# A change to a kernel

A Trainium2 kernel in raw Bass. Each change is traced through the code before it is run; then its result is given, and at the end why.

## The inputs

From the reference program:

~~~python
kernel_name = 'mk_pixart_seq_d4_seqx_r8_3824c5'
~~~

The reference program's inputs, by name, type and shape:

~~~text
x: float32 [16, 256, 128]
cond_1024: float32 [16, 128]
ctx_1024: float32 [16, 1601, 128]
L0_xcond_W_mod: float32 [128, 768]
L0_xcond_b_mod: float32 [768]
L0_xcond_W_qkv: float32 [128, 384]
L0_xcond_b_qkv: float32 [384]
L0_xcond_W_proj: float32 [128, 128]
L0_xcond_b_proj: float32 [128]
L0_xcond_W_qc: float32 [128, 128]
L0_xcond_b_qc: float32 [128]
L0_xcond_W_kvc: float32 [128, 256]
L0_xcond_b_kvc: float32 [256]
L0_xcond_W_cproj: float32 [128, 128]
L0_xcond_b_cproj: float32 [128]
L0_xcond_W_mlp1: float32 [128, 512]
L0_xcond_b_mlp1: float32 [512]
L0_xcond_W_mlp2: float32 [512, 128]
L0_xcond_b_mlp2: float32 [128]
L1_xcond_ln_gamma: float32 [128]
L1_xcond_ln_beta: float32 [128]
L1_xcond_Wq: float32 [128, 128]
L1_xcond_Wk: float32 [128, 128]
L1_xcond_Wv: float32 [128, 128]
L1_xcond_router_W: float32 [384, 3]
L1_xcond_router_b: float32 [3]
L1_xcond_e_w1: float32 [3, 384, 256]
L1_xcond_e_b1: float32 [3, 256]
L1_xcond_e_w2: float32 [3, 256, 128]
L1_xcond_e_b2: float32 [3, 128]
L1_xcond_gate_w1: float32 [384, 128]
L1_xcond_gate_b1: float32 [128]
L1_xcond_gate_w2: float32 [128, 128]
L1_xcond_gate_b2: float32 [128]
L1_xcond_out_w: float32 [128, 128]
L1_xcond_out_b: float32 [128]
L2_xcond_Wq: float32 [128, 128]
L2_xcond_bq: float32 [128]
L2_xcond_Wkv: float32 [128, 256]
L2_xcond_bkv: float32 [256]
L2_xcond_Wp: float32 [128, 128]
L2_xcond_bp: float32 [128]
L2_xcond_Wss_q: float32 [128, 256]
L2_xcond_bss_q: float32 [256]
L2_xcond_Wss_kv: float32 [128, 256]
L2_xcond_bss_kv: float32 [256]
L3_xcond_adaln_w: float32 [128, 768]
L3_xcond_adaln_b: float32 [768]
L3_xcond_qkv_w: float32 [128, 384]
L3_xcond_qkv_b: float32 [384]
L3_xcond_sa_proj_w: float32 [128, 128]
L3_xcond_sa_proj_b: float32 [128]
L3_xcond_q_w: float32 [128, 128]
L3_xcond_q_b: float32 [128]
L3_xcond_kv_w: float32 [128, 256]
L3_xcond_kv_b: float32 [256]
L3_xcond_ca_proj_w: float32 [128, 128]
L3_xcond_ca_proj_b: float32 [128]
L3_xcond_fc1_w: float32 [128, 512]
L3_xcond_fc1_b: float32 [512]
L3_xcond_fc2_w: float32 [512, 128]
L3_xcond_fc2_b: float32 [128]
~~~

## The kernel

This version passes the check below. Parts that the changes do not touch are left out, as marked.

~~~python
from contextlib import ExitStack
from itertools import accumulate
import concourse.bass as bass
# ... lines 4 to 9 stand in the diff
AX = mybir.AxisListType
P = 128
B = 16
NQ = 256
QT = NQ // P
S = 1601
D = 128
H = 16
# ... lines 18 to 27 stand in the diff
MLP = 512
MC = MLP // P
GELU_SCALE, GELU_CUBE = 0.7978845608028654, 0.044715
def after(b, per, k):
    return b * per + k + 1
def wait(eng, sem, value):
    if isinstance(value, int) and value < 1:
        return
    eng.wait_ge(sem, value)
def wait_apart(eng, sem, value, met):
# ... lines 38 to 43 left out
class Semaphores:
    def __init__(self, nc):
        self.nc, self.taken = nc, []
    def __enter__(self):
        return self
    def __call__(self, name):
        self.taken.append(self.nc.alloc_semaphore(name))
# ... lines 51 to 58 left out
class Attention:
    def __init__(self, name, keys, x_src, x_dst, wq, wk, wv, wo, bq, bk, bv, bo, eps, ctx=None, ctx_ln=None,
                 q_cols=None, k_cols=None, gate=None, mlp=None, after=None):
        self.name, self.keys, self.x_src, self.x_dst = name, keys, x_src, x_dst
        self.wq, self.wk, self.wv, self.wo = wq, wk, wv, wo
        self.bq, self.bk, self.bv, self.bo = bq, bk, bv, bo
        self.eps = eps
        self.ctx = ctx
        self.ctx_ln = ctx_ln
        self.q_cols = q_cols
        self.k_cols = k_cols
        self.gate = gate
        self.mlp = mlp
        self.after = after
# ... lines 73 to 76 left out
    out, at = [], 0
# ... lines 78 to 82 left out
class Chain:
    def __init__(self, eng, sem, base):
        self.eng, self.sem, self.base, self.n = eng, sem, base, 0
# ... lines 86 to 107 left out
        link.join()
        link(eng.tensor_tensor(y, y, t, ALU.mult))
        link.join()
# ... lines 111 to 117 stand in the diff
    total, at, out = sum(weight), 0.0, []
    for it, w in zip(items, weight):
        out.append((lo + (hi - lo) * (at + 0.5 * w) / total, it))
        at += w
    return out
def max_units(keys):
# ... lines 124 to 130 stand in the diff
    def __init__(self, key, keys, items, lead):
        self.key, self.keys, self.items, self.lead = key, keys, items, lead
        self.kt = -(-keys // P)
        self.last = keys - (self.kt - 1) * P
        self.has_ctx = items[0][0].ctx is not None
        self.units = max_units(keys)
        self.nseg = sum(1 for segs in self.units for s in segs if s[0] == 0)
        self.groups = [(0, min(8, self.kt))] + ([(8, self.kt - 8)] if self.kt > 8 else [])
        def before(count):
            return [0] + list(accumulate(count(spec) for spec, _ in items))
        self.cols_to = before(lambda spec: 1 if spec.q_cols or spec.k_cols else 0)
        self.norm_to = before(lambda spec: 1 if spec.ctx_ln else 0)
        self.mlp_to = before(lambda spec: 1 if spec.mlp else 0)
        self.res_to = before(lambda spec: 1 + (1 if spec.gate is not None else 0) + (2 if spec.mlp else 0))
        self.lin_to = before(lambda spec: 2 if spec.gate is not None else 1)
PLACES_LAYER0 = {
    "c": {"o0": 0.0492, "cs": 0.0597, "o1": 0.0689, "kq": 0.0838, "ot": 0.0975, "proj": 0.1314, "v0": 0.1443,
          "st1": 0.1464, "ln2": 0.1524, "ca": 0.1897, "v1": 0.2734, "x2t": 0.274, "h": 0.3617, "ctx0": 0.4189,
          "tanh": 0.4634, "k0": 0.4655, "ldx": 0.4731, "ctx1": 0.5255, "ldc": 0.5355, "ln": 0.5961, "gm": 0.6386,
          "fc2": 0.7822, "xt": 0.8466, "lda": 0.8665, "k1": 0.888, "q": 0.9551, "ldr": 0.9557, "st2": 0.98,
          "Rt": (0.0335, 0.0383)},
    "z": {"o0": 0.1357, "o1": 0.2, "kq": 0.2689, "ln": 0.3229, "ot": 0.4104, "ldx": 0.4278, "proj": 0.4529, "st1": 0.4679,
          "v0": 0.6946, "xt": 0.7516, "k0": 0.8115, "ldr": 0.98, "lda": 0.98, "q": 0.98, "Rt": (0.9739, 0.1855)},
    "lead": 0.6089,
}
PLACES_LAYERS23 = {
    "c": {"kq": 0.0, "ln": 0.0131, "cs": 0.0316, "v0": 0.0441, "o0": 0.0515, "o1": 0.0537, "ot": 0.0689, "proj": 0.1281,
          "ca": 0.1616, "xt": 0.1932, "ln2": 0.1973, "v1": 0.2369, "st1": 0.2929, "q": 0.3211, "x2t": 0.3542, "h": 0.3645,
          "tanh": 0.4567, "ctx0": 0.5124, "ldx": 0.6187, "gm": 0.6707, "ctx1": 0.7038, "ldc": 0.7509, "fc2": 0.8115,
          "k0": 0.8271, "ldr": 0.8315, "k1": 0.889, "lda": 0.922, "st2": 0.9222, "Rt": (0.037, 0.0389)},
    "z": {"ln": 0.1012, "kq": 0.1471, "o0": 0.2, "o1": 0.2, "v0": 0.2511, "xt": 0.2788, "ldx": 0.4332, "lda": 0.6034,
          "ot": 0.7529, "proj": 0.7613, "q": 0.9575, "st1": 0.9607, "ldr": 0.98, "k0": 0.98, "Rt": (0.98, 0.1639)},
    "lead": 0.6052,
}
def body_plan(streams, late_x, places):
    marks = []
    macros = []
    for q in range(QUADS):
        for s in streams:
# ... lines 170 to 188 left out
    for s in streams:
# ... lines 190 to 200 left out
        for pos, (_, off, m) in placed:
            if m[2] == len(s.units) - 1 and m[1] in (3, 7):
                half = m[1] // 4
# ... lines 204 to 241 left out
    marks.sort(key=lambda m: m[0])
    return [t for _, t in marks]
def stage_list(streams, late_x, places):
    plan = body_plan(streams, late_x, places)
    first = min(-3 - s.lead for s in streams)
    last = max(len(s.items) - s.lead for s in streams)
    out = []
    for b in range(first, last + 1):
        for s, off, tok in plan:
            i = b + off + s.lead
            if 0 <= i < len(s.items):
                spec = s.items[i][0]
                if tok[0] in ("cs", "ca") and not spec.ctx_ln:
                    continue
                if tok[0] == "lda" and not (spec.q_cols or spec.k_cols):
                    continue
                if tok[0] == "st" and tok[1] != (1 if spec.mlp else 0):
                    continue
                if tok[0] in ("ln2", "x2t", "h", "tanh", "gm", "fc2") and not spec.mlp:
                    continue
                out.append((tok, s, i))
    return out
ACT_RING = ("S", "T", "xt", "q", "ctx", "k", "v", "Rt", "ot", "proj", "x2t", "h", "fc2")
PE_WORK = {"S": 0.23, "T": 0.23, "V": 0.52, "M": 0.23, "xt": 0.37, "q": 0.6, "ctx": (1.02, 0.63), "k": (1.9, 1.22), "v": (1.98, 1.31), "Rt": 0.25,
           "o": 0.6, "ot": 0.37, "proj": 0.64, "x2t": 0.43, "h": 1.92, "fc2": 1.98}
ACT_WORK = {"S": 1.03, "T": 1.03, "oev": 0.39, "xt": 0.39, "q": 0.94, "ctx": (1.02, 0.65), "k": (1.05, 0.7), "v": (1.03, 0.86), "Rt": 0.37,
            "ot": 0.48, "proj": 0.38, "x2t": 0.59, "h": 1.9, "fc2": 0.38, "tanh": 1.05}
DVE_WORK = {"M": 1.26, "Rn": 1.15, "ln": 1.0, "ln2": 1.0, "cs": 0.9, "ca": 2.2, "gm": 1.21, "o": 0.65}
SELF_WORK = 0.5
LATENCY, SLACK = 0.2, 0.25
MAX_LATE, MAX_EARLY = 2, 12
class Clocks:
    def __init__(self):
        self.pe = self.act = self.dve = 0.0
        self.a_free, self.d_free = [0.0] * RING_A, [0.0] * RING_D
    def work(self, table, s, tok):
        w = table.get(tok[0], 0.0)
        if tok[0] in ("ctx", "k", "v"):
            return (w[tok[1]] if s.has_ctx else SELF_WORK) if w else 0.0
        return w
    def banks_free(self):
        return max(self.d_free[-RING_D], self.d_free[1 - RING_D])
    def take(self, tok, s):
        k = tok[0]
        tail = k == "M" and s.units[tok[2]][0][2] < P
        if k in ACT_RING:
            self.pe = max(self.pe, self.a_free[-RING_A])
        if k == "M":
            self.pe = max(self.pe, self.banks_free())
        if k == "o":
            self.pe = max(self.pe, self.d_free[-RING_D])
        self.pe += self.work(PE_WORK, s, tok) * (0.4 if tail else 1.0)
        act, dve = self.work(ACT_WORK, s, tok), self.work(DVE_WORK, s, tok) * (0.45 if tail else 1.0)
        if act:
            self.act = (max(self.act, self.pe + LATENCY) if k != "tanh" else self.act) + act
            if k in ACT_RING:
                self.a_free.append(self.act)
        if dve:
            start = max(self.dve, self.pe + LATENCY) if k in ("M", "o") else self.dve
            self.dve = start + dve
            if k == "M":
                self.d_free += [start + dve / 2, self.dve]
            if k == "o":
                self.d_free.append(self.dve)
def merge_maxima(prog):
    clocks, out, late, used = Clocks(), [], [], set()
    def put(item):
        clocks.take(item[0], item[1])
        out.append(item)
    for n, item in enumerate(prog):
        if n in used:
            continue
        tok, s, i = item
        if tok[0] == "M":
            late.append(item)
        while late and (clocks.banks_free() <= clocks.pe + SLACK or len(late) > MAX_LATE or (tok[0] == "Rn" and any(m[1] is s for m in late))):
            put(late.pop(0))
        if tok[0] == "M":
            continue
        if tok[0] in ("S", "T", "V", "k", "v", "h", "fc2", "ctx", "q") and not late and clocks.banks_free() <= clocks.pe + SLACK:
            for m in range(n + 1, min(len(prog), n + 1 + MAX_EARLY)):
                if m not in used and prog[m][0][0] in ("M", "kq", "Rn"):
                    if prog[m][0][0] == "M" and prog[m][0][1:] != (0, 0):
                        used.add(m)
                        put(prog[m])
                    break
        put(item)
    return out
def attention_phase(nc, nm, streams, cols_d, rows_d, ident_d, late_x, fill_late, places):
    PROG = merge_maxima(stage_list(streams, late_x, places))
    na, nd, ns, nv, no, out_before, values_before = {}, {}, {}, {}, {}, {}, {}
    for tok, s, i in PROG:
        if tok[0] in ACT_RING:
            na[tok, s.key, i] = len(na)
        if tok[0] == "M":
# ... lines 337 to 340 left out
        if tok[0] in ("S", "T"):
# ... lines 342 to 356 left out
        tok, key, i = unit
        return nv[("V", tok[1], 2 * tok[2] + 1 if tok[0] == "S" else last_keys[key]), key, i]
    def a_done(tok, s, i):
        return na[tok, s.key, i] + 1
    def last_score(s, i):
        return a_done(("T", QUADS - 1) if s.last < P else ("S", QUADS - 1, s.kt // 2 - 1, 1), s, i)
    with Semaphores(nc) as sems, ExitStack() as ctx:
        def sb(name, shape, dt=F32):
            return ctx.enter_context(nc.sbuf_tensor(f"{nm}_{name}", shape, dt))
        def sem(name):
            return sems(f"{nm}_{name}")
        aunit = [ctx.enter_context(nc.psum_tensor(f"{nm}_aunit{i}", [P, 1024], F32)) for i in range(RING_A)]
        dbank = [ctx.enter_context(nc.psum_tensor(f"{nm}_dbank{i}", [P, 512], F32)) for i in range(RING_D)]
        obank = ctx.enter_context(nc.psum_tensor(f"{nm}_obank", [P, 512], F32))
        NC = cols_d.shape[2]
        ident, one = sb("ident", [P, P]), sb("one", [1, 1])
        mhalf = sb("mhalf", [P, 16])
        probs = [sb(f"probs{i}", [P, 2, 2, NQ]) for i in range(RING_P)]
        raw, raw_row, row = (probs[i][:].rearrange("p a i (b d) -> p (a i b) d", d=D) for i in range(3))
# ... lines 376 to 382 left out
            w.bq, w.bk, w.bv = (sb(f"{m}_{n}", [P, 1]) for n in ("bq", "bk", "bv"))
# ... lines 384 to 387 left out
        for s in streams:
            m = s.key
            s.xin, s.xres = sb(f"{m}_xin", [P, QT, D]), sb(f"{m}_xres", [P, QT, D])
            s.acols, s.gate = sb(f"{m}_acols", [P, NC]), sb(f"{m}_gate", [P, D])
# ... lines 392 to 407 stand in the diff
            if s.has_ctx:
                s.cin, s.srct = sb(f"{m}_cin", [P, s.kt, D]), sb(f"{m}_srct", [P, s.keys])
# ... lines 410 to 419 left out
            s.filled, s.zeroed = sem(f"{m}_filled"), sem(f"{m}_zeroed")
            s.fills = 6 if s.last == P else 10
# ... lines 422 to 431 stand in the diff
            s.ln2_st, s.ln2_p, s.x_ln2 = sem(f"{m}_ln2_stats"), sem(f"{m}_ln2_small"), sem(f"{m}_x_ln2")
            s.g_p, s.g_e, s.g_h = sem(f"{m}_g_p"), sem(f"{m}_g_e"), sem(f"{m}_g_h")
            s.d_lin2, s.d_x2, s.x_out = sem(f"{m}_d_lin2"), sem(f"{m}_d_x2"), sem(f"{m}_x_out")
        consts, ones_set, biases = sem("consts"), sem("ones_set"), sem("biases")
        a_full, a_free = sem("act_ring_full"), sem("act_ring_free")
        d_full, d_free = sem("dve_ring_full"), sem("dve_ring_free")
        pv, o_ev = sem("values_done"), sem("out_moved")
        by_key = {s.key: s for s in streams}
        block = ctx.enter_context(nc.Block())
        N_CONSTS = 1 + sum(8 + (4 if spec.mlp else 0) for spec in specs)
        @block.sync
        def _(sp):
            def const(dst, src, slow=False):
                sp.dma_start(dst, src, allow_slow_non_contiguous=slow).then_inc(consts, 16)
            def col(v):
# ... lines 447 to 463 left out
            for tok, s, i in PROG:
                k, (spec, n), w = tok[0], s.items[i], i % 2
                if k == "ldx":
                    if spec.after:
                        key, first = spec.after
# ... lines 469 to 471 left out
                elif k == "lda":
                    if i:
                        sp.wait_ge(a_free, a_done(("xt",), s, i - 1))
                        if s.has_ctx:
                            sp.wait_ge(a_free, a_done(("ctx", len(s.groups) - 1), s, i - 1))
                    sp.dma_start(s.acols[:], cols_d[n]).then_inc(s.a_cols, 16)
                elif k == "ldc":
                    if i:
                        sp.wait_ge(a_full, a_done(("ctx", len(s.groups) - 1), s, i - 1))
                    src, kt = spec.ctx[n], s.kt
                    sp.dma_start(s.cin[:, 0:kt - 1, :], src[0:(kt - 1) * P, :].rearrange("(t p) d -> p t d", p=P)).then_inc(s.c_in, 16)
                    sp.dma_start(s.cin[0:s.last, kt - 1, :], src[(kt - 1) * P:s.keys, :]).then_inc(s.c_in, 16)
                elif k == "kq":
                    sp.wait_ge(s.filled, s.fills)
# ... lines 486 to 506 stand in the diff
                    sp.dma_start(s.xres[:], spec.x_src[n].rearrange("(t p) d -> p t d", p=P)).then_inc(s.x_res, 16)
                    if spec.gate is not None:
# ... lines 509 to 523 left out
        def _(dve):
            def fill(s):
# ... lines 526 to 532 left out
                if s.last < P:
                    dve.wait_ge(s.zeroed, 2)
                    for i in range(2):
                        dve.memset(s.vaug[i][SET_ROWS:s.last, full], 1.0).then_inc(s.filled, 1)
# ... lines 537 to 541 left out
                    fill(s)
            dve.memset(one[:], 1.0)
            dve.wait_ge(consts, 16 * N_CONSTS)
# ... lines 545 to 559 stand in the diff
                dve.tensor_copy(spec.w.bq[:], dbank[0][:, 2 * j:2 * j + 1])
                ins = dve.tensor_copy(spec.w.bk[:], dbank[0][:, 2 * j + 1:2 * j + 2])
            ins.then_inc(biases, 1)
            dve.wait_ge(biases, 3)
            for tok, s, i in PROG:
                k, (spec, n) = tok[0], s.items[i]
                if k == "M":
                    _, p, u = tok
                    segs = s.units[u]
                    cnt, width = len(segs), segs[0][2]
                    first = sum(1 for v in s.units[:u] for g in v if g[0] == segs[0][0])
                    for par in range(2):
                        N = nd[tok, s.key, i, par]
# ... lines 573 to 579 stand in the diff
                    dve.wait_ge(d_free, nd[("M", 4 * half + 3, len(s.units) - 1), s.key, i, 1] + 1)
# ... lines 581 to 593 stand in the diff
                    for t in range(QT):
                        dve.bn_stats(s.stats[:, t, :], s.xin[:, t, :]).then_inc(s.ln_st, 1)
                    dve.wait_ge(s.ln_st, 2 * QT * i + QT)
# ... lines 597 to 639 left out
        def _(act):
            act.wait_ge(consts, 16 * N_CONSTS)
            act.wait_ge(biases, 3)
            for tok, s, i in PROG:
# ... lines 644 to 656 left out
                elif k == "oev":
                    q = tok[1]
                    half = streams.index(s)
# ... lines 660 to 663 left out
                elif k == "xt":
                    act.wait_ge(a_full, N + 1)
                    if i:
                        act.wait_ge(a_full, a_done(("q",) if s.has_ctx else ("v", 0), s, i - 1))
                    if spec.q_cols:
                        act.wait_ge(s.a_cols, 16 * (s.cols_to[i] + 1))
                        act.activation(s.xmt[:], src[:, 0:NQ], ACT.Identity, bias=column(s.acols, spec.q_cols[1]),
                                       scale=column(s.acols, spec.q_cols[0])).then_inc(a_free, 1)
                    else:
# ... lines 673 to 681 stand in the diff
                    act.wait_ge(a_full, N + 1)
                    if i and tok[1] == 0:
                        act.wait_ge(a_full, a_done(("v", len(s.groups) - 1), s, i - 1))
                    dst = s.srct[:, t0 * P:t0 * P + width]
                    if spec.k_cols:
                        act.wait_ge(s.a_cols, 16 * (s.cols_to[i] + 1))
                        act.activation(dst, src[:, 0:width], ACT.Identity, bias=column(s.acols, spec.k_cols[1]),
                                       scale=column(s.acols, spec.k_cols[0])).then_inc(a_free, 1)
                    else:
                        act.activation(dst, src[:, 0:width], ACT.Identity).then_inc(a_free, 1)
                elif k == "k":
                    t0, cnt = s.groups[tok[1]]
# ... lines 694 to 701 stand in the diff
                    if i == 0 and tok[1] == 0:
                        act.wait_ge(s.filled, s.fills)
                    if i >= 2 and tok[1] == 0:
                        act.wait_ge(pv, nv[("V", QUADS - 1, s.kt - 1), s.key, i - 2] + 1)
                    full = cnt if t0 + cnt < s.kt or s.last == P else cnt - 1
                    part = src[:].rearrange("p (t h d) -> p t h d", t=8, d=HD)
                    ins = act.activation(s.vaug[i % 2][:, t0:t0 + full, :, 0:HD], part[:, 0:full], ACT.Identity)
                    if full < cnt:
                        ins = act.activation(s.vaug[i % 2][0:s.last, s.kt - 1, :, 0:HD], part[0:s.last, full], ACT.Identity)
                    ins.then_inc(a_free, 1)
# ... lines 712 to 719 stand in the diff
                        act.wait_ge(a_full, a_done(("proj",), s, i - 1))
                    act.activation(s.ont[:], src[:, 0:NQ], ACT.Identity, bias=w.bv[:]).then_inc(a_free, 1)
                elif k == "proj":
                    act.wait_ge(a_full, N + 1)
                    wait(act, s.d_x1, i)
                    act.activation(s.x1a[:].rearrange("p t d -> p (t d)"), src[:, 0:NQ], ACT.Identity).then_inc(a_free, 1)
                elif k == "x2t":
                    act.wait_ge(a_full, N + 1)
# ... lines 728 to 744 left out
        def _(pool):
# ... lines 746 to 753 left out
            for tok, s, i in PROG:
# ... lines 755 to 767 left out
                elif k == "ca":
                    j = s.norm_to[i]
                    pool.wait_ge(s.c_st, 2 * s.kt * (j + 1))
# ... lines 771 to 773 left out
                    pool.tensor_tensor(s.cs_y[:], s.cs_v[:], mhalf[:, 0:s.kt], ALU.pow).then_inc(s.c_p, 1)
                    pool.wait_ge(s.c_p, 3 * j + 3)
                    for t in range(s.kt):
                        rows = s.last if t == s.kt - 1 else P
                        pool.tensor_scalar(s.cin[0:rows, t, :], s.cin[0:rows, t, :], s.cs_m[0:rows, t:t + 1], s.cs_y[0:rows, t:t + 1],
# ... lines 779 to 805 stand in the diff
                    pool.tensor_tensor(s.x1a[:], s.x1a[:], w.bo_rows[:].unsqueeze(1).to_broadcast([P, QT, D]), ALU.add).then_inc(s.d_lin, 1)
                    pool.wait_ge(s.d_lin, s.lin_to[i] + 1)
                    if spec.gate is not None:
                        pool.tensor_tensor(s.x1a[:], s.x1a[:], s.gate[:].unsqueeze(1).to_broadcast([P, QT, D]), ALU.mult).then_inc(s.d_lin, 1)
                        pool.wait_ge(s.d_lin, s.lin_to[i] + 2)
                    wait(pool, s.d_x2, s.mlp_to[i])
# ... lines 812 to 849 left out
        def _(pe):
# ... lines 851 to 858 left out
            for tok, s, i in PROG:
                k, (spec, n), b2 = tok[0], s.items[i], i % 2
                w = spec.w
                if k in ACT_RING:
                    N = na[tok, s.key, i]
                    dst = aunit[N % RING_A]
# ... lines 865 to 887 stand in the diff
                    tail = s.last < P and t == s.kt - 1
                    if t == 0:
                        wait(pe, o_ev, out_before[tok, s.key, i])
                    pe.wait_ge(a_free, a_done(("T", q) if tail else ("S", q, t // 2, 1), s, i))
                    half = streams.index(s)
                    for h4 in range(4):
                        pp, par = h4 // 2, h4 % 2
# ... lines 895 to 898 left out
                        ins = pe.matmul(obank[32 * h4:32 * h4 + HD + 1, half * NQ:(half + 1) * NQ], s.vaug[i % 2][:, t, 4 * q + h4, :], src,
                                        start=(t == 0), stop=(t == s.kt - 1))
                    ins.then_inc(pv, 1)
# ... lines 902 to 916 stand in the diff
                    half = tok[1]
                    pe.wait_ge(s.m_hl, 2 * (2 * i + half + 1))
                    for qt in range(QT):
                        ins = pe.transpose(dst[0:16, qt * P:(qt + 1) * P], s.mhl[half][:, qt].rearrange("p a s b -> p (a s b)"), ident[:])
                    ins.then_inc(a_full, 1)
# ... lines 922 to 929 left out
                elif k == "ctx":
                    t0, cnt = s.groups[tok[1]]
# ... lines 932 to 939 left out
                elif k == "k":
                    t0, cnt = s.groups[tok[1]]
                    src, end = (s.srct if s.has_ctx else s.xmt), min(s.keys, (t0 + cnt) * P)
                    pe.wait_ge(a_free, a_done(("ctx", tok[1]) if s.has_ctx else ("xt",), s, i))
                    for at in range(t0 * P, end, 512):
                        width = min(512, end - at)
                        ins = pe.matmul(dst[:, at - t0 * P:at - t0 * P + width], w.wkp[:], src[:, at:at + width], start=True, stop=True)
                    ins.then_inc(a_full, 1)
                elif k == "v":
                    t0, cnt = s.groups[tok[1]]
# ... lines 950 to 994 left out
def modulation(nc, w, cols_d, rows_d, ident_d):
    with Semaphores(nc) as sems, ExitStack() as ctx:
        def sb(name, shape, dt=F32):
            return ctx.enter_context(nc.sbuf_tensor(f"mod_{name}", shape, dt))
        def sem(name):
            return sems(f"mod_{name}")
        ident = sb("ident", [P, P])
        cond = sb("cond", [B, D])
        half, tanh_, silu = sb("half", [B, D]), sb("tanh", [B, D]), sb("silu", [B, D])
# ... lines 1004 to 1037 left out
        columns = col_of[0] + kv_cols + col_of[1] + anchor
# ... lines 1039 to 1096 left out
        for tok in plan:
# ... lines 1098 to 1101 left out
def expert_layer(nc, w, x_src, x_dst, ctx_d, cols_d, rows_d, ident_d, nb):
    KEYS, KT = S, -(-S // P)
# ... lines 1104 to 1106 left out
    TG = [(g, min(4, KT - g)) for g in range(0, KT, 4)]
# ... lines 1108 to 1111 left out
    PROG = expert_stages(nb, len(TG))
# ... lines 1113 to 1122 left out
    with Semaphores(nc) as sems, ExitStack() as ctx:
        def sb(name, shape, dt=F32):
            return ctx.enter_context(nc.sbuf_tensor(f"moe_{name}", shape, dt))
        def sem(name):
            return sems(f"moe_{name}")
        def bank(name):
            return ctx.enter_context(nc.psum_tensor(f"moe_bank_{name}", [P, 512], F32))
# ... lines 1130 to 1152 left out
        sums, tot, rec = [sb(f"sums{i}", [P, QT, NCH]) for i in range(2)], sb("tot", [P, QT]), sb("rec", [P, QT])
# ... lines 1154 to 1600 left out
    def own(prefix, name, x_src, x_dst, qkv, qkv_b, wo, bo, first_col, gate, after=None):
# ... lines 1602 to 1605 left out
    def cross(prefix, name, x_src, x_dst, q, q_b, kv, kv_b, wo, bo, eps, ctx_ln, q_cols, k_cols, mlp, after=None):
# ... lines 1607 to 1635 left out
        array = _np.ascontiguousarray(value)
# ... lines 1637 to 1641 left out
~~~

## The check

Each version is built for the chip and then run in the instruction-level simulator with its race detector on. The run must end, and the outputs must be finite and agree with the reference within bounds. A version can fail by a data race, a semaphore race, a deadlock, NaN or inf, wrong values, a read of memory that it has not written, or a refusal by the build. The simulator fills memory that was never written with NaN and refuses most reads of bytes that still belong to an earlier tile.

## Change 1, to the kernel above

~~~diff
--- before.py
+++ after.py
@@ -4,6 +4,7 @@
 from concourse import mybir
 F32 = mybir.dt.float32
 BF16 = mybir.dt.bfloat16
+F32R = mybir.dt.float32r
 I32 = mybir.dt.int32
 ALU = mybir.AluOpType
 ACT = mybir.ActivationFunctionType
@@ -18,10 +19,12 @@
 HD = D // H
 PAIRS = H // 2
 QUADS = H // 4
-ROWS = 64
-MAX_ROW = 62
-K_PART = (0, 0, 0, 1, 1, 2)
-Q_PART = (0, 1, 2, 0, 1, 0)
+TILES = 4
+ROWS = P // TILES
+MAX_ROW = 30
+PARTS = 3
+K_LOW = (False, True, False)
+Q_LOW = (False, False, True)
 LAG = 2
 RING_S = 3
 RING_P0 = 8
@@ -111,7 +114,7 @@
 RING_A = 2
 RING_D = 3
 RING_P = 6
-K_ROWS = 48
+K_ROWS = PARTS * HD
 SET_ROWS = 64
 def spread(items, lo, hi, weight=None):
     weight = weight or [1.0] * len(items)
@@ -124,7 +127,7 @@
     if keys <= 256:
         return [[(qt, 0, keys, qt * keys) for qt in range(QT)]]
     out = [[(qt, at, 512, 0)] for qt in range(QT) for at in range(0, keys - keys % 512, 512)]
-    tail = keys % 512
+    tail = keys % 512 + keys % 2
     out.append([(qt, keys - tail, tail, qt * tail) for qt in range(QT)])
     return out
 class Stream:
@@ -392,16 +395,15 @@
             s.stats, s.agg = sb(f"{m}_stats", [P, QT, 6]), sb(f"{m}_agg", [P, QT, 2])
             s.rs_v, s.rs_y, s.rs_m = (sb(f"{m}_{n}", [P, QT]) for n in ("rs_v", "rs_y", "rs_m"))
             s.xn, s.xmt = sb(f"{m}_xn", [P, QT, D]), sb(f"{m}_xmt", [P, NQ])
-            s.qf, s.qsp = sb(f"{m}_qf", [P, NQ]), sb(f"{m}_qsp", [P, 3, NQ], BF16)
-            s.kf, s.ksp = sb(f"{m}_kf", [P, s.keys]), sb(f"{m}_ksp", [P, 3, s.keys], BF16)
-            s.qst = [sb(f"{m}_qst{i}", [P, PAIRS, NQ], BF16) for i in range(2)]
-            s.kst = [sb(f"{m}_kst{i}", [P, PAIRS, s.keys], BF16) for i in range(2)]
+            s.qlo, s.qhi = sb(f"{m}_qlo", [P, NQ]), sb(f"{m}_qhi", [P, NQ])
+            s.klo, s.khi = sb(f"{m}_klo", [P, s.keys]), sb(f"{m}_khi", [P, s.keys])
+            s.qst = [sb(f"{m}_qst{i}", [P, QUADS, NQ]) for i in range(2)]
+            s.kst = [sb(f"{m}_kst{i}", [P, QUADS, s.keys]) for i in range(2)]
             s.vaug = [sb(f"{m}_vaug{i}", [P, s.kt, H, HD + 1]) for i in range(2)]
-            s.maxs = sb(f"{m}_maxs", [P, 2, QT, 2, 4, s.nseg])
-            s.negm = [sb(f"{m}_negm{i}", [P, QT, 2, 4]) for i in range(2)]
-            s.mbf = [sb(f"{m}_mbf{i}", [P, QT, 2, 4], BF16) for i in range(2)]
-            s.mhl = [sb(f"{m}_mhl{i}", [P, QT, 2, 2, 4]) for i in range(2)]
-            s.mrow = [sb(f"{m}_mrow{i}", [16, NQ], BF16) for i in range(2)]
+            s.maxs = sb(f"{m}_maxs", [P, 2, QT, TILES, 2, s.nseg])
+            s.negm = [sb(f"{m}_negm{i}", [P, QT, TILES, 2]) for i in range(2)]
+            s.mhl = [sb(f"{m}_mhl{i}", [P, QT, TILES, 2, 2]) for i in range(2)]
+            s.mrow = sb(f"{m}_mrow", [16, NQ])
             s.osb = sb(f"{m}_osb", [P, QUADS, NQ])
             s.rden, s.onr, s.ont = sb(f"{m}_rden", [P, QT, H]), sb(f"{m}_onr", [P, QT, D]), sb(f"{m}_ont", [P, NQ])
             s.x1a, s.x1 = sb(f"{m}_x1a", [P, QT, D]), sb(f"{m}_x1", [P, QT, D])
@@ -422,10 +424,9 @@
             s.x_in, s.a_cols, s.c_in = sem(f"{m}_x_in"), sem(f"{m}_a_cols"), sem(f"{m}_c_in")
             s.ln_st, s.ln_p, s.x_ln = sem(f"{m}_ln_stats"), sem(f"{m}_ln_small"), sem(f"{m}_x_ln")
             s.c_st, s.c_p, s.c_ln = sem(f"{m}_ctx_stats"), sem(f"{m}_ctx_small"), sem(f"{m}_c_ln")
-            s.q_r, s.q_mid, s.q_sp = sem(f"{m}_q_rest"), sem(f"{m}_q_mid"), sem(f"{m}_q_split")
-            s.k_hi, s.k_r, s.k_mid, s.k_sp = sem(f"{m}_k_high"), sem(f"{m}_k_rest"), sem(f"{m}_k_mid"), sem(f"{m}_k_split")
+            s.q_sp, s.k_hi, s.k_sp = sem(f"{m}_q_split"), sem(f"{m}_k_high"), sem(f"{m}_k_split")
             s.q_st, s.k_st = sem(f"{m}_q_stacked"), sem(f"{m}_k_stacked")
-            s.m_neg, s.m_bf, s.m_hl = sem(f"{m}_max_neg"), sem(f"{m}_max_bf"), sem(f"{m}_max_hi_lo")
+            s.m_neg, s.m_hl = sem(f"{m}_max_neg"), sem(f"{m}_max_hi_lo")
             s.m_st = [sem(f"{m}_max_stacked0"), sem(f"{m}_max_stacked1")]
             s.d_den = sem(f"{m}_denominators")
             s.x_res, s.d_lin, s.d_x1 = sem(f"{m}_x_res"), sem(f"{m}_d_lin"), sem(f"{m}_d_x1")
@@ -486,21 +487,21 @@
                     if i >= 2:
                         sp.wait_ge(a_full, last_score(s, i - 2))
                     sp.wait_ge(s.q_sp, i + 1)
-                    for t in range(6):
-                        for par in range(2):
-                            lo = par * ROWS
-                            sp.dma_start(s.qst[w][lo + t:lo + K_ROWS:6, :, :], s.qsp[lo:lo + ROWS, Q_PART[t], :]).then_inc(s.q_st, 16)
+                    for t in range(PARTS):
+                        src = s.qlo if Q_LOW[t] else s.qhi
+                        for lo in range(0, P, ROWS):
+                            sp.dma_start(s.qst[w][lo + t:lo + K_ROWS:PARTS, :, :], src[lo:lo + ROWS, :].unsqueeze(1)).then_inc(s.q_st, 16)
                     sp.wait_ge(s.k_sp, i + 1)
-                    for t in range(6):
-                        for par in range(2):
-                            lo = par * ROWS
-                            sp.dma_start(s.kst[w][lo + t:lo + K_ROWS:6, :, :], s.ksp[lo:lo + ROWS, K_PART[t], :]).then_inc(s.k_st, 16)
+                    for t in range(PARTS):
+                        src = s.klo if K_LOW[t] else s.khi
+                        for lo in range(0, P, ROWS):
+                            sp.dma_start(s.kst[w][lo + t:lo + K_ROWS:PARTS, :, :], src[lo:lo + ROWS, :].unsqueeze(1)).then_inc(s.k_st, 16)
                 elif k == "mr":
                     half = tok[1]
                     sp.wait_ge(a_free, a_done(("Rt", half), s, i))
-                    for par in range(2):
-                        at = par * ROWS + MAX_ROW
-                        sp.dma_start(s.qst[w][at:at + 2, 4 * half:4 * half + 4, :], s.mrow[half][par * 8:par * 8 + 8, :]).then_inc(s.m_st[half], 16)
+                    for tile in range(TILES):
+                        at = tile * ROWS + MAX_ROW
+                        sp.dma_start(s.qst[w][at:at + 2, 2 * half:2 * half + 2, :], s.mrow[tile * 4:tile * 4 + 4, :]).then_inc(s.m_st[half], 16)
                 elif k == "ldr":
                     wait(sp, s.d_x1, i)
                     wait(sp, s.d_x2, s.mlp_to[i])
@@ -545,15 +546,15 @@
             for spec in specs:
                 w = spec.w
                 for dst, src in ((w.wqp, w.wq), (w.wkp, w.wk)):
-                    for par in range(2):
-                        dve.tensor_copy(dst[:, par * ROWS:(par + 1) * ROWS].rearrange("p (d b) -> p d b", b=PAIRS),
-                                        src.rearrange("p (b par d) -> p par d b", par=2, d=HD)[:, par])
+                    for tile in range(TILES):
+                        dve.tensor_copy(dst[:, tile * ROWS:(tile + 1) * ROWS].rearrange("p (d g) -> p d g", g=QUADS),
+                                        src.rearrange("p (g tile d) -> p tile d g", tile=TILES, d=HD)[:, tile])
                 if spec.mlp:
                     dve.tensor_scalar(w.b1_half[:], w.b1[:], 0.5, None, ALU.mult)
                 for i in range(2):
-                    for par in range(2):
-                        ins = dve.tensor_copy(w.browp[:, i, par * ROWS:(par + 1) * ROWS].rearrange("p (d b) -> p d b", b=PAIRS),
-                                              w.brow[:, i, :].rearrange("p (b par d) -> p par d b", par=2, d=HD)[:, par])
+                    for tile in range(TILES):
+                        ins = dve.tensor_copy(w.browp[:, i, tile * ROWS:(tile + 1) * ROWS].rearrange("p (d g) -> p d g", g=QUADS),
+                                              w.brow[:, i, :].rearrange("p (g tile d) -> p tile d g", tile=TILES, d=HD)[:, tile])
             ins.then_inc(biases, 1)
             dve.wait_ge(biases, 2)
             for j, spec in enumerate(specs):
@@ -573,7 +574,7 @@
                         if u == 0 and p % 4 == 0 and i:
                             dve.wait_ge(s.m_neg, 2 * (i - 1) + p // 4 + 1)
                         dve.wait_ge(d_full, N + 1)
-                        dst = s.maxs[:, p // 4, segs[0][0]:segs[0][0] + cnt, par, p % 4, first]
+                        dst = s.maxs[:, p // 4, segs[0][0]:segs[0][0] + cnt, 2 * (p % 2) + par, p % 4 // 2, first]
                         dve.tensor_reduce(dst, dbank[N % RING_D][:, 0:cnt * width].rearrange("p (s c) -> p s c", s=cnt), AX.X, ALU.max).then_inc(d_free, 1)
                 elif k == "Rn":
                     half = tok[1]
@@ -581,13 +582,6 @@
                     wait(dve, s.m_hl, 2 * (2 * i + half - 1))
                     dve.tensor_reduce(s.negm[half][:].rearrange("p t a b -> p (t a b)"), s.maxs[:, half].rearrange("p t a b c -> p (t a b) c"), AX.X, ALU.max,
                                       negate=True).then_inc(s.m_neg, 1)
-                    dve.wait_ge(s.m_neg, 2 * i + half + 1)
-                    if i:
-                        dve.wait_ge(a_full, a_done(("Rt", half), s, i - 1))
-                    dve.tensor_copy(s.mbf[half][:], s.negm[half][:]).then_inc(s.m_bf, 1)
-                    dve.wait_ge(s.m_bf, 2 * i + half + 1)
-                    dve.tensor_copy(s.mhl[half][:, :, :, 0, :], s.mbf[half][:]).then_inc(s.m_hl, 1)
-                    dve.tensor_tensor(s.mhl[half][:, :, :, 1, :], s.negm[half][:], s.mbf[half][:], ALU.subtract).then_inc(s.m_hl, 1)
                 elif k == "ln":
                     dve.wait_ge(s.x_in, (i + 1) * 16)
                     wait(dve, s.x_ln, i * QT)
@@ -673,9 +667,9 @@
                         act.activation(s.xmt[:], src[:, 0:NQ], ACT.Identity).then_inc(a_free, 1)
                 elif k == "q":
                     act.wait_ge(a_full, N + 1)
-                    wait(act, s.q_st, i * 16 * 12)
-                    act.activation(s.qf[:], src[:, 0:NQ], ACT.Identity, bias=w.bq[:])
-                    act.activation(s.qsp[:, 0, :], src[:, 0:NQ], ACT.Identity, bias=w.bq[:]).then_inc(a_free, 1)
+                    wait(act, s.q_st, i * 16 * PARTS * TILES)
+                    act.activation(s.qlo[:], src[:, 0:NQ], ACT.Identity, bias=w.bq[:])
+                    act.activation(s.qhi[:].bitcast(F32R), src[:, 0:NQ], ACT.Identity, bias=w.bq[:]).then_inc(a_free, 1)
                 elif k == "ctx":
                     t0, cnt = s.groups[tok[1]]
                     width = min(s.keys, (t0 + cnt) * P) - t0 * P
@@ -694,8 +688,8 @@
                     at, width = t0 * P, min(s.keys, (t0 + cnt) * P) - t0 * P
                     act.wait_ge(a_full, N + 1)
                     if i and tok[1] == 0:
-                        act.wait_ge(s.k_st, i * 16 * 12)
-                    act.activation(s.kf[:, at:at + width], src[:, 0:width], ACT.Identity, bias=w.bk[:]).then_inc(a_free, 1)
+                        act.wait_ge(s.k_st, i * 16 * PARTS * TILES)
+                    act.activation(s.klo[:, at:at + width], src[:, 0:width], ACT.Identity, bias=w.bk[:]).then_inc(a_free, 1)
                 elif k == "v":
                     t0, cnt = s.groups[tok[1]]
                     act.wait_ge(a_full, N + 1)
@@ -712,8 +706,8 @@
                 elif k == "Rt":
                     half = tok[1]
                     act.wait_ge(a_full, N + 1)
-                    wait(act, s.m_st[half], i * 32)
-                    act.activation(s.mrow[half][:], src[0:16, 0:NQ], ACT.Identity).then_inc(a_free, 1)
+                    wait(act, s.m_st[1 - half], (i + half) * 64)
+                    act.activation(s.mrow[:], src[0:16, 0:NQ], ACT.Identity).then_inc(a_free, 1)
                 elif k == "ot":
                     act.wait_ge(a_full, N + 1)
                     if i:
@@ -779,27 +773,26 @@
                                            ALU.add, ALU.mult).then_inc(s.c_ln, 1)
                 elif k == "q":
                     pool.wait_ge(a_free, a_done(tok, s, i))
-                    pool.tensor_tensor(s.qf[:], s.qf[:], s.qsp[:, 0, :], ALU.subtract).then_inc(s.q_r, 1)
-                    pool.wait_ge(s.q_r, i + 1)
-                    pool.tensor_copy(s.qsp[:, 1, :], s.qf[:]).then_inc(s.q_mid, 1)
-                    pool.wait_ge(s.q_mid, i + 1)
-                    pool.tensor_tensor(s.qsp[:, 2, :], s.qf[:], s.qsp[:, 1, :], ALU.subtract).then_inc(s.q_sp, 1)
+                    pool.tensor_tensor(s.qlo[:], s.qlo[:], s.qhi[:], ALU.subtract).then_inc(s.q_sp, 1)
                 elif k == "k":
                     t0, cnt = s.groups[tok[1]]
                     part = slice(t0 * P, min(s.keys, (t0 + cnt) * P))
                     pool.wait_ge(a_free, a_done(tok, s, i))
                     if i and tok[1] == 0:
-                        pool.wait_ge(s.k_st, i * 16 * 12)
-                    done = len(s.groups) * i + tok[1] + 1
-                    pool.tensor_copy(s.ksp[:, 0, part], s.kf[:, part]).then_inc(s.k_hi, 1)
-                    pool.wait_ge(s.k_hi, done)
-                    pool.tensor_tensor(s.kf[:, part], s.kf[:, part], s.ksp[:, 0, part], ALU.subtract).then_inc(s.k_r, 1)
-                    pool.wait_ge(s.k_r, done)
-                    pool.tensor_copy(s.ksp[:, 1, part], s.kf[:, part]).then_inc(s.k_mid, 1)
-                    pool.wait_ge(s.k_mid, done)
-                    ins = pool.tensor_tensor(s.ksp[:, 2, part], s.kf[:, part], s.ksp[:, 1, part], ALU.subtract)
+                        pool.wait_ge(s.k_st, i * 16 * PARTS * TILES)
+                    pool.tensor_copy(s.khi[:, part].bitcast(F32R), s.klo[:, part]).then_inc(s.k_hi, 1)
+                    pool.wait_ge(s.k_hi, len(s.groups) * i + tok[1] + 1)
+                    ins = pool.tensor_tensor(s.klo[:, part], s.klo[:, part], s.khi[:, part], ALU.subtract)
                     if tok[1] == len(s.groups) - 1:
                         ins.then_inc(s.k_sp, 1)
+                elif k == "Rn":
+                    half = tok[1]
+                    pool.wait_ge(s.m_neg, 2 * i + half + 1)
+                    if i:
+                        pool.wait_ge(a_full, a_done(("Rt", half), s, i - 1))
+                    pool.tensor_copy(s.mhl[half][:, :, :, 0, :].bitcast(F32R), s.negm[half][:]).then_inc(s.m_hl, 1)
+                    pool.wait_ge(s.m_hl, 2 * (2 * i + half) + 1)
+                    pool.tensor_tensor(s.mhl[half][:, :, :, 1, :], s.negm[half][:], s.mhl[half][:, :, :, 0, :], ALU.subtract).then_inc(s.m_hl, 1)
                 elif k == "proj":
                     pool.wait_ge(a_free, a_done(tok, s, i))
                     pool.wait_ge(s.x_res, s.res_to[i + 1] * 16)
@@ -865,23 +858,22 @@
                     wait(pe, a_free, N - RING_A + 1)
                 if k == "S":
                     _, q, j, pp = tok
-                    pair = 2 * q + pp
                     if j == 0 and pp == 0 and q % 2 == 0:
-                        pe.wait_ge(s.m_st[q // 2], (i + 1) * 32)
+                        pe.wait_ge(s.m_st[q // 2], (i + 1) * 64)
                     for h in range(2):
                         for par in range(2):
                             t = 2 * j + h
-                            lo = par * ROWS
-                            ins = pe.matmul(dst[:, par * 512 + h * NQ:par * 512 + (h + 1) * NQ], s.kst[b2][lo:lo + ROWS, pair, t * P:(t + 1) * P],
-                                            s.qst[b2][lo:lo + ROWS, pair, :], start=True, stop=True)
+                            lo = (2 * pp + par) * ROWS
+                            ins = pe.matmul(dst[:, par * 512 + h * NQ:par * 512 + (h + 1) * NQ], s.kst[b2][lo:lo + ROWS, q, t * P:(t + 1) * P].bitcast(F32R),
+                                            s.qst[b2][lo:lo + ROWS, q, :].bitcast(F32R), start=True, stop=True)
                     ins.then_inc(a_full, 1)
                 elif k == "T":
                     q = tok[1]
                     for pp in range(2):
                         for par in range(2):
-                            lo = par * ROWS
-                            ins = pe.matmul(dst[0:s.last, par * 512 + pp * NQ:par * 512 + (pp + 1) * NQ], s.kst[b2][lo:lo + ROWS, 2 * q + pp, (s.kt - 1) * P:s.keys],
-                                            s.qst[b2][lo:lo + ROWS, 2 * q + pp, :], start=True, stop=True)
+                            lo = (2 * pp + par) * ROWS
+                            ins = pe.matmul(dst[0:s.last, par * 512 + pp * NQ:par * 512 + (pp + 1) * NQ], s.kst[b2][lo:lo + ROWS, q, (s.kt - 1) * P:s.keys].bitcast(F32R),
+                                            s.qst[b2][lo:lo + ROWS, q, :].bitcast(F32R), start=True, stop=True)
                     ins.then_inc(a_full, 1)
                 elif k == "V":
                     _, q, t = tok
@@ -902,15 +894,16 @@
                 elif k == "M":
                     _, p, u = tok
                     if u == 0 and p == 0:
-                        pe.wait_ge(s.q_st, (i + 1) * 16 * 12)
-                        pe.wait_ge(s.k_st, (i + 1) * 16 * 12)
+                        pe.wait_ge(s.q_st, (i + 1) * 16 * PARTS * TILES)
+                        pe.wait_ge(s.k_st, (i + 1) * 16 * PARTS * TILES)
                     for g, (qt, at, width, col) in enumerate(s.units[u]):
                         for par in range(2):
-                            lo = par * ROWS
+                            lo = (2 * (p % 2) + par) * ROWS
                             if g == 0:
                                 wait(pe, d_free, nd[tok, s.key, i, par] - RING_D + 1)
-                            ins = pe.matmul(dbank[nd[tok, s.key, i, par] % RING_D][:, col:col + width], s.qst[b2][lo:lo + MAX_ROW, p, qt * P:(qt + 1) * P],
-                                            s.kst[b2][lo:lo + MAX_ROW, p, at:at + width], start=True, stop=True)
+                            ins = pe.matmul(dbank[nd[tok, s.key, i, par] % RING_D][:, col:col + width],
+                                            s.qst[b2][lo:lo + MAX_ROW, p // 2, qt * P:(qt + 1) * P].bitcast(F32R),
+                                            s.kst[b2][lo:lo + MAX_ROW, p // 2, at:at + width].bitcast(F32R), start=True, stop=True)
                             if g == len(s.units[u]) - 1:
                                 ins.then_inc(d_full, 1)
                 elif k == "Rt":
~~~

### Trace

1. The hunks, in order.
   - Header: adds `F32R`.
   - Constants: `TILES = 4`, `ROWS` 64 to 32, `MAX_ROW` 62 to 30, `PARTS = 3`. `K_ROWS` goes 48 to 24.
   - `max_units`: the tail becomes even.
   - Buffers: `qlo/qhi/klo/khi` replace `qf/qsp/kf/ksp`. `qst/kst` become fp32 `[P, 4, n]`, `maxs/negm/mhl` are reshaped, and `mrow` becomes one buffer.
   - Semaphores: the mid and rest ones go, and `m_bf` goes.
   - SP: 12 DMAs each for `q_st` and `k_st`, and 4 per half for `m_st`.
   - DVE: weight permutation, index of `maxs`, and the split of the maxima removed.
   - ACT: `q`, `k`, `Rt`.
   - Pool: `q`, `k`, new `Rn`.
   - PE: `S`, `T`, `M` on four row tiles in F32R.

2. Tail. 1601 % 512 = 65, plus 1 gives 66, so the last unit starts at 1535 and ends at 1601, inside `kst`. Key 1535 is counted twice, harmless to a maximum. The second segment is at column 66 and ends at 132, inside 512. For 256 keys the early return applies.

3. Layout. `(p (g tile d))` puts head 4g+tile, element d, at partition 32·tile + 4d + g. The DMA destination `qst[w][lo + t:lo + K_ROWS:PARTS]` has 8 partitions by 4 groups. For t=2, lo=96 these are 98, 101, …, 119. Source order 4d+g matches (d, g), and each side holds 32·NQ elements. The parts are hi·hi, klo·qhi, khi·qlo, so the dropped product is lo·lo. This closes.

4. Maxima. Pair p=5, par=1 is head 11: group 2, tile 3. `maxs` gets half 1, tile 2·1+1=3, group 5%4//2=0, that is group 2 within half 1. `mhl` flattens to 16 rows as (tile, s, b). `mrow[12:16]` goes to partitions 126:128 and groups 2:4 as (s, b). This matches `qst[at:at+2, 2*half:2*half+2]`.

5. Do rows 24 to 29 and the ones of rows 30 and 31 have a writer? The body of `fill` is left out, so whether it covers the new rows is not visible, and no finding rests on it. `SET_ROWS` is 64 and the printed `vaug` tail 64:65 still fits 1601 keys.

6. Counts. `q_st` and `k_st` get PARTS·TILES = 12 DMAs of 16, 192 per item, and every printed wait uses that. `m_st` gets 4·16 = 64, and PE waits `(i + 1) * 64`. `m_hl` gets two per half: for i=1, half=1 Pool's mid wait is 2·3+1 = 7, after the copy, and PE's `Rt` waits 8. DVE's wait before rewriting `negm[1]` is 2·(2+1−1) = 4, which item 0's half 1 reached. These agree.

7. Does the new Pool `Rn` race? It reads `negm` after `m_neg >= 2*i + half + 1`, and writes `mhl` after the earlier `Rt` transpose through `a_full`. The subtraction waits for the copy through `m_hl`. Both operands are in SBUF. The `k` path has the same wait through `k_hi`. `qlo` is rewritten by ACT only after `q_st` shows that both groups of reads have landed. No open pair there.

8. Single `mrow`: half 0 of item i waits `m_st[1] >= i*64`, and half 1 waits `m_st[0] >= (i+1)*64`. Each covers the DMA that read the previous contents. It also forces Rt0, mr0, Rt1 in the program. Does the plan issue them so? The tuples are `"Rt": (0.9739, 0.1855)` and the like, but the lines that place `Rt` and `mr` are left out. If Rt1 came before Rt0 on ACT, it would wait for ever. That cannot be settled from the printed lines.

9. Space: `kst` per buffer was 8·1601·2 = 25,616 bytes and is now 4·1601·4, the same. `ksp` plus `kf` was 9,606 + 6,404, now 12,808. `qst` is unchanged at 4,096. Space does not grow.

10. Operands in F32R. The engines' writes into `qhi`, `khi` and the high maxima are through `.bitcast(F32R)`. The low parts are fp32 remainders that the matmul reads as F32R. Moving widths are 256, 512 and 66, all even. `T` has 65 stationary columns. The Trainium skill does not say that an odd stationary count is refused, and tile positions 0/32/64/96 are legal. Nothing printed shows a refusal.

11. PSUM banks under four row tiles. `aunit` is 1024 fp32, two banks of 512. In `S` one token has one `pp`. With pp=0, bank 0 gets tile 0 for h=0 and h=1, and bank 1 gets tile 1. With pp=1, tiles 2 and 3 write another unit of the ring. Each bank sees one row tile, so `S` closes. In `M`, each `par` has its own `dbank`, every segment comes from one row tile, and reuse waits for `d_free`.

12. In `T`, `pp` is an inner loop: `lo = (2 * pp + par) * ROWS`, destination `dst[0:s.last, par * 512 + pp * NQ:...]`.
    - pp=0, par=0: lo=0, bank 0, columns 0:256.
    - pp=0, par=1: lo=32, bank 1, columns 0:256.
    - pp=1, par=0: lo=64, bank 0, columns 256:512.
    - pp=1, par=1: lo=96, bank 1, columns 256:512.
    So row tiles 0 and 2 both write bank 0, partitions 0 to 64, hence the same quadrants. Row tiles 1 and 3 do the same in bank 1. Does anything order them? The only increment is after the last matmul, and no wait lies between. Before, `lo = par * ROWS` kept one row tile per bank.

13. Is queue order enough? The Trainium skill's page on PSUM says that different row tiles may not access one bank at the same time and that software must keep them apart. It reports a collision error, or wrong sums for small outputs, from two such TensorE writes of one tiling mode into one bank × quadrant. The TensorE page has matmuls on distinct row groups run concurrently, starting about 4 ns apart, and in-order completion does not keep them apart. The intervening matmul is on yet another row tile and writes 256 columns, so it does not separate tile 0's write from tile 2's. `T` is met for the stream with 1601 keys, where `s.last` is 65. The suspicion stands.

14. Ranking. The conflict in `T` follows from printed lines on every item of the long stream. The `Rt` order in step 8 is only possible, since its placement is unseen. Counts, layouts and buffer reuse close. The forecast is a PSUM bank conflict between row tiles 0 and 2 in the first `T` unit, with the uncertainty that the simulator may order TensorE's writes by its queue alone.

Verdict before the run: it fails with a data race (chance of passing: 42 in 100).

### Result

The version failed with a data race.

~~~text
PsumBankConflict: PSUM bank conflict (core 0): PE WRITE(pa_aunit0) and the earlier PE WRITE(pa_aunit0) both use PSUM bank 0, partitions 0-31, and nothing orders them: the earlier instruction is PE instruction #675 and engine PE is only synchronized with PE instructions through #656. PSUM collision: two Tensor Engine matmuls from different row tiles (stationary operands at SBUF partitions 0 and 64, tiling mode 32x128) write the same PSUM bank quadrant (partitions 0-64 and 0-64) without ordering. The PE array runs different row tiles of one tiling mode concurrently; on trn2 this is NRT error 1004 (PSUM_COLLISION) at 4 or more fp32 columns per matmul and silently wrong sums at 1-2 columns.
Prior Instruction I-14617 :  PE Matmult wait:S[pa_act_ring_free]>=81 out=[dt.float32@pa_aunit0_set:[[1024, 65], [1, 256]]] in=[dt.float32r@pa_c_qst0_set:[[1024, 32], [1, 256]], dt.float32r@pa_c_kst0_set+1536:[[6404, 32], [1, 65]]] start_tensor_calc=True stop_tensor_calc=True tile_size=(32, 128) tile_position=(0, 0) 
Current Instruction I-14619 :  PE Matmult out=[dt.float32@pa_aunit0_set+256:[[1024, 65], [1, 256]]] in=[dt.float32r@pa_c_qst0_set+65536:[[1024, 32], [1, 256]], dt.float32r@pa_c_kst0_set+411392:[[6404, 32], [1, 65]]] start_tensor_calc=True stop_tensor_calc=True tile_size=(32, 128) tile_position=(64, 0) 
~~~

## Trying a fix

Step 12 names this fault: I-14617 at tile position (0, 0) and I-14619 at (64, 0) are pp=0 and pp=1 with par=0, both in bank 0 of `pa_aunit0`. Four row tiles share two banks, so pp=1 must wait for pp=0's completion.

~~~diff
--- before.py
+++ after.py
@@ -427,4 +427,5 @@
             s.q_sp, s.k_hi, s.k_sp = sem(f"{m}_q_split"), sem(f"{m}_k_high"), sem(f"{m}_k_split")
             s.q_st, s.k_st = sem(f"{m}_q_stacked"), sem(f"{m}_k_stacked")
+            s.t_half, s.tails = sem(f"{m}_tail_half"), 0
             s.m_neg, s.m_hl = sem(f"{m}_max_neg"), sem(f"{m}_max_hi_lo")
             s.m_st = [sem(f"{m}_max_stacked0"), sem(f"{m}_max_stacked1")]
@@ -875,4 +876,8 @@
                             ins = pe.matmul(dst[0:s.last, par * 512 + pp * NQ:par * 512 + (pp + 1) * NQ], s.kst[b2][lo:lo + ROWS, q, (s.kt - 1) * P:s.keys].bitcast(F32R),
                                             s.qst[b2][lo:lo + ROWS, q, :].bitcast(F32R), start=True, stop=True)
+                        if pp == 0:
+                            s.tails += 1
+                            ins.then_inc(s.t_half, 1)
+                            pe.wait_ge(s.t_half, s.tails)
                     ins.then_inc(a_full, 1)
                 elif k == "V":
~~~

The increment sits on the matmul of pp=0, par=1, which completes after par=0, so the wait covers both banks before row tiles 2 and 3 write them. The count rises by one per `T` token in program order, so it cannot deadlock. One semaphore per stream is added where change 1 removed five. The single `mrow` and the precision in F32R remain as later risks, since the first collision may have hidden them. Chance of passing: 80 in 100.

The patched version passed the check.

The run confirms that the wait removes the reported conflict and that no second fault shows in the simulator; the patched version was not run on a chip. The patch cures the fault and keeps all of change 1. It gives up the overlap of row tiles 0 and 1 with 2 and 3 in `T`, and orders slightly more than the banks need: pp=1, par=0 also waits for par=1.

## Why change 1 failed

The rule is in the Trainium skill's PSUM page and in the message: TensorE writes from different row tiles of one tiling mode into one bank quadrant must be synchronised by software. Before the change `lo = par * ROWS` gave one row tile per bank, so `T` needed no wait.

The fault would reach a chip: at 256 fp32 columns per matmul that page and the message give error 1004. Change 1 was not run on a chip.

The trace in hindsight. Steps 12 and 13 decided it and hold: the bank follows `par`, the row tile follows `pp` and `par`, and queue order does not separate row tiles. The message settles the doubt in step 14 whether queue order of TensorE might satisfy the simulator: it does not. The patched version's pass settles in the simulator the open doubts of steps 5 and 10, the unseen `fill` and the F32R operands, since the patch touches neither. It also settles step 8: the plan, unchanged by the patch, issues `Rt` in an order that the single `mrow` allows. What step 11 says of `S` holds within one token; across tokens the two ring units receive other row tiles in turn, and `wait(pe, a_free, N - RING_A + 1)` keeps those writes apart.

To carry over. When a matmul is repacked onto more row tiles of the array, list row tile against PSUM bank for every unit, the remainder unit included, and see that writes from different row tiles of one tiling mode into one bank quadrant are ordered by a semaphore wait, which may be the one that already guards reuse of the bank, or by an explicit drain, or give them different banks.
